# A change to a kernel

A Trainium2 kernel in raw Bass. Each change is traced through the code before it is run; then its result is given, and at the end why.

## The inputs

From the reference program:

~~~python
kernel_name = 'mk_cond_resid_d2_seqx_r4_99b236'
~~~

The reference program's inputs, by name, type and shape:

~~~text
x: float32 [32, 64, 1024]
itok_B_2_6: int32 [32]
condB_codebook: float32 [32]
L0_cond_W_gate: float32 [2752, 1024]
L0_cond_W_up: float32 [2752, 1024]
L0_cond_W_down: float32 [1024, 2752]
L0_cond_A_gate: float32 [1, 16, 16, 1024]
L0_cond_B_gate: float32 [1, 16, 2752, 16]
L0_cond_A_up: float32 [1, 16, 16, 1024]
L0_cond_B_up: float32 [1, 16, 2752, 16]
L0_cond_A_down: float32 [1, 16, 16, 2752]
L0_cond_B_down: float32 [1, 16, 1024, 16]
L1_cond_weight: float32 [1024, 1024]
L1_cond_scale_log: float32 [1024, 8, 1]
L1_cond_lora_A: float32 [64, 1024]
L1_cond_lora_B: float32 [1024, 64]
~~~

## The kernel

This version passes the check below. Parts that the changes do not touch are left out, as marked.

~~~python
import concourse.bass as bass
from concourse import mybir
from contextlib import ExitStack
F32 = mybir.dt.float32
F32R = mybir.dt.float32r
I32 = mybir.dt.int32
U8 = mybir.dt.uint8
ALU = mybir.AluOpType
ACT = mybir.ActivationFunctionType
AX = mybir.AxisListType
P = 128
BATCH, SEQ, H = 32, 64, 1024
# ... lines 13 to 20 left out
NB = 3
KT = H // P
NT = F // P
FREST = F - NT * P
FT = NT + 1
FC = 3
HT = H // P
# ... lines 28 to 38 left out
LN_B = FT + HT
# ... lines 40 to 56 left out
def build(nc, x_in, idx_in, code_in, w_in, agu_in, bgu_in, ad_in, bd_in, qw_in, slog_in, qa_in, qb_in,
          mask_gu_in, out):
    ctx = ExitStack()
    with ctx:
        def sb(name, shape, dt=F32):
            return ctx.enter_context(nc.sbuf_tensor(name, shape, dt))
        def sem(name):
            return ctx.enter_context(nc.semaphore(name))
# ... lines 65 to 67 left out
        bgu_g = dram("bgu_gathered", [NG, FT, NPAIR, 2 * RANK, 2 * P])
# ... lines 69 to 75 left out
        act_both = sb("act_both", [P, FT + NT, TG], F32R)
        act_hi, act_lo = act_both[:, 0:FT, :], act_both[:, FT:FT + NT, :]
# ... lines 78 to 81 left out
        b_stack = sb("b_stack", [P, NB, 2 * P], F32R)
        t_gu = sb("t_gu", [P, 2, NB, 2 * P], F32R)
        t_d = sb("t_d", [P, NB, 2 * P], F32R)
        t_masked = sb("t_masked", [P, TG])
        t_rounded = sb("t_rounded", [P, TG], F32R)
        mask_gu = sb("mask_gu", [P, BG // 2 + 2])
        gated = sb("gated", [P, 2, TG])
        x1 = sb("x1", [P, 2, TG])
        room = sb("room", [P, KT * TG])
        x_staged = room[:, :].rearrange("p (k n) -> p k n", k=KT)
        x_raw = x_staged[:, 0:2, :]
        q_room = room[:, 2 * TG:KT * TG].rearrange("p (b n) -> p b n", n=QW)
        q_w, q_scale, q_recip, q_value, q_out, q_delta, q_acc, q_acc2 = (q_room[:, i, :] for i in range(8))
        q_b, q_b_first = q_out, t_masked[:, 0:PIECES[0][1]]
        q_mask = sb("q_mask", [P, 6, QW], U8)
        q_a = sb("q_a", [2 * LRANK, P])
        qa_stack = sb("qa_stack", [2 * LRANK, P], F32R)
        qb_hi = sb("qb_hi", [2 * LRANK, QW], F32R)
        qb_lo = sb("qb_lo", [2 * LRANK, QW], F32R)
        code = sb("code", [P, NCODE])
        small = x_raw[:, 1, TG - NCODE:TG]
        amax = sb("amax", [P, 1])
        thr = sb("thr", [P, NCODE + 1])
        idx_raw = sb("idx_raw", [1, BATCH], I32)
        idx_f = x1[0:1, 0, TG - 2 * BATCH:TG].rearrange("p (a n) -> p a n", a=2)
        idx = sb("idx", [1, BATCH], I32)
        def f32(ap):
            return ap.bitcast(F32)
        w_first = gated[:, :, :].rearrange("p a n -> p (a n)")
        b_second = x_raw.rearrange("p a (b n) -> p (a b) n", n=2 * P)[:, 0:NB, :]
        UP0_PARTS = (slice(0, UNIT // 2), slice(UNIT // 2, UNIT))
        FIRST_PARTS = (slice(0, 2), slice(2, 4), slice(4, 6), slice(6, KT))
        e_all = x1[:, :, :].rearrange("p a n -> p (a n)").rearrange("p (b n) -> p b n", n=KT * H // P)
        e_scale, e_recip, sn, sr, sp_, s1, s2 = (e_all[:, i, :] for i in range(7))
        sx = e_scale
        def bank(name):
            return ctx.enter_context(nc.psum_tensor(name, [P, TG], F32))
        gate_ps = [bank("gate_ps0"), bank("gate_ps1")]
        up_ps = [bank("up_ps0"), bank("up_ps1")]
        t_wide = ctx.enter_context(nc.psum_tensor("t_wide", [P, 2 * TG], F32))
        t_ps = t_wide[:, 0:TG]
        out_ps = [t_wide[:, TG:2 * TG], bank("out_ps1")]
        td_ps = [t_ps, gate_ps[0]]
        code_ps = bank("code_ps")[:, 0:NCODE]
        idx_loaded, code_loaded, masks_loaded = sem("idx_loaded"), sem("code_loaded"), sem("masks_loaded")
        slog_loaded, scale_stored = sem("slog_loaded"), sem("scale_stored")
        a_gathered, b_gathered, d_gathered = sem("a_gathered"), sem("b_gathered"), sem("d_gathered")
        w_loaded = [sem("w_loaded0"), sem("w_loaded1")]
        x_loaded = [sem("x_loaded0"), sem("x_loaded1")]
        b_first_loaded = sem("b_first_loaded")
        w_first_loaded, a_first_rounded = sem("w_first_loaded"), sem("a_first_rounded")
        up_first_rounded, up_first_split = sem("up_first_rounded"), sem("up_first_split")
        zero_made, zero_rounded, t_zeroed = sem("zero_made"), sem("zero_rounded"), sem("t_zeroed")
        b_early_gathered, b_rest_gathered = sem("b_early_gathered"), sem("b_rest_gathered")
        b_second_loaded, b_second_copied = sem("b_second_loaded"), sem("b_second_copied")
        b_first_last_copied, b_second_last_copied = sem("b_first_last_copied"), sem("b_second_last_copied")
        b_loaded, q_loaded, q_ab_loaded = sem("b_loaded"), sem("q_loaded"), sem("q_ab_loaded")
        q_scale_loaded = sem("q_scale_loaded")
        q_begun = sem("q_begun")
        q_ab_rounded, q_ab_split = sem("q_ab_rounded"), sem("q_ab_split")
        x_first_loaded = [sem(f"x_first_loaded{i}") for i in range(len(FIRST_PARTS))]
        x1_loaded = sem("x1_loaded")
        exp_step = sem("exp_step")
        w_rounded, w_split = sem("w_rounded"), sem("w_split")
        x_rounded, x_split = sem("x_rounded"), sem("x_split")
        b_rounded, b_split = sem("b_rounded"), sem("b_split")
        silu_done, act_rounded = sem("silu_done"), sem("act_rounded")
        prod_done, act_split, evac_done = sem("prod_done"), sem("act_split"), sem("evac_done")
        t_masked_s, t_rounded_s, t_rest_s = sem("t_masked_s"), sem("t_rounded_s"), sem("t_rest_s")
        t_summed, t_lower = sem("t_summed"), sem("t_lower")
        t_hi_placed, t_lo_placed = sem("t_hi_placed"), sem("t_lo_placed")
        xsum_done = sem("xsum_done")
        x1_stored, x1_free = sem("x1_stored"), sem("x1_free")
# ... lines 155 to 161 stand in the diff
            return w[:, slot, :].rearrange("p (k c) -> p k c", k=KT)
        def is_ad(at):
            return U_AD <= at < U_D
        NARROW = P // 2
        R0, R1, R2, R3 = (slice(32 * j, 32 * j + 32) for j in range(4))
        LEFT, RIGHT = slice(0, P), slice(P, 2 * P)
        B_LO_ROWS, B_LO_OF = slice(P // 2, P), slice(0, NB, 2)
        def lo_hi_place(t, pair):
            return t[R2 if pair % 2 == 0 else R3, 2 * (pair // 2), LEFT if pair % 2 == 0 else RIGHT]
        def hi_lo_place(t, pair):
            return (t[R1, 0, LEFT], t[R2, 1, LEFT], t[R3, 1, RIGHT], t[R0, 2, RIGHT])[pair]
        def is_a(at):
            return U_A <= at < U_A + 2
        def a_parts(c):
            for h, w in enumerate((w_hi, w_lo)):
                tiles = by_tile(w, c % SLOTS)
                hi, lo = tiles[:, :, 0:NARROW], tiles[:, :, NARROW:P]
                if is_ad(c):
                    yield hi, lo, raw_by_tile(c, False)[:, :, h * NARROW:(h + 1) * NARROW]
                else:
                    raw = w_raw[:, c % 2, :].rearrange("p (m b c k) -> p k m b c", m=2, b=2, k=KT)[:, :, :, h, :]
                    yield (hi.rearrange("p k (m c) -> p k m c", m=2), lo.rearrange("p k (m c) -> p k m c", m=2), raw)
        t_rest, t_lower_rows = gated[0:NARROW, 0, :], gated[0:NARROW, 1, :]
        def by_pair(t, s):
            return t[:, s * HALF_TG:(s + 1) * HALF_TG].rearrange("r (s n) -> r s n", s=2)
        def by_token(t, s, m):
            return t[0:NARROW, s * HALF_TG:(s + 1) * HALF_TG].rearrange("r (s m n) -> r s m n", s=2, n=SEQ)[:, :, m, :]
        def wide(row, s):
            return t_wide[row:row + NARROW, s * TG:(s + 1) * TG].rearrange("r (s w n) -> r s w n", s=2, w=2)
        def raw_by_tile(c, last):
            raw, at = w_raw[:, c % 2, :], c if last else c % U_FFN
            if U_A <= at < U_A + 2 or is_ad(at):
                return raw.rearrange("p (c k) -> p k c", k=KT)
            return raw.rearrange("p (k c) -> p k c", k=KT)
        def loop(engine, end):
            return nc.Fori(0, end, engines=[engine.engine], hint_back_edge=True)
        block = ctx.enter_context(nc.Block())
        @block.sync
        def _(sp):
            def wait(semaphore, value):
                sp.wait_ge(semaphore, value)
                sp.nop(nofuse=True)
            def load_unit(c, half, src):
                if half is not None:
                    wait(w_split, half * 2 + (c - 1))
                sp.dma_start(w_raw[:, c % 2, :], src).then_inc(w_loaded[c % 2], 16)
            def a_gu(g, s):
                return agu_g[bass.ds(g, 1), s, :, :, :, :].rearrange("a p m b n -> (a p) (m b n)")
            def a_d(g, s):
                return ad_g[bass.ds(g, 1), s, :, :, :].rearrange("a p b n -> (a p) (b n)")
            def w_eff(o):
                return weff_d[:, :, o * P:(o + 1) * P]
            def load_x(m, j, src):
                wait(x_split, m - 1)
                sp.dma_start(x_raw[:, j % 2, :], src[:, j, :]).then_inc(x_loaded[j % 2], 16)
            def by_row(src, pairs):
                return src[:, :, pairs, :, :].rearrange("a t c r n -> r (a t c) n")
            def load_b(n, src, width):
                wait(b_split, n + 1)
                sp.dma_start(b_raw[R2, :, 0:width], by_row(src, slice(0, 3))).then_inc(b_loaded, 16)
                sp.dma_start(b_raw[R3, :, 0:width], by_row(src, slice(1, 4))).then_inc(b_loaded, 16)
                sp.dma_start(b_raw[R0, B_LO_OF, 0:width], by_row(src, slice(0, 4, 3))).then_inc(b_loaded, 16)
                sp.dma_start(b_raw[R1, B_LO_OF, 0:width], by_row(src, slice(0, 4, 3))).then_inc(b_loaded, 16)
                sp.dma_start(b_raw[0:64, 1, 0:width],
                             src[:, :, 1:3, :, :].rearrange("a t c r n -> (a t c r) n")).then_inc(b_loaded, 16)
            def adapter(g, b):
                return bass.ds(sp.value_load(idx[0:1, bass.ds(g * BG + b, 1)], min_val=0, max_val=NADAPT - 1), 1)
            def gather_a(g, s, b, one):
                sp.dma_start(agu_g[bass.ds(g, 1), bass.ds(s, 1), :, :, b, :].rearrange("a s p m n -> (a s p) m n"),
                             agu_in[one, :, :, :].rearrange("a p m n -> (a p) m n")).then_inc(a_gathered, 16)
            def gather_b(g, s, b, one, part=slice(0, FT), gathered=b_gathered):
# ... lines 233 to 283 left out
            def b_source(g, n):
                if n < FT:
                    return bgu_g[bass.ds(g, 1), n:n + 1, :, :, :]
                return bd_g[bass.ds(g, 1), n - FT:n - FT + 1, :, :, :]
            def ffn(g, last, first_group=False):
                half = g * (U_FFN // 2)
                def before(c):
                    if 41 <= c <= 5 + 2 * NT and c % 2 == 1:
                        q = (c - 5) // 2
                        load_b(g * LN_B + q, b_source(g, q), 2 * P)
                    if 52 <= c <= 73 and (c - 52) % 3 == 0:
                        n = FT + (c - 52) // 3
                        load_b(g * LN_B + n, b_source(g, n), P)
# ... lines 297 to 304 left out
                def unit(c):
# ... lines 306 to 308 left out
                    elif c < U_D:
                        load_unit(c, half, w_in[c - U_P, :, :])
                    elif c < U_FFN:
                        load_unit(c, half, w_in[c - U_P - FC, :, :])
                    elif last:
                        load_unit(c, half, w_eff(c - U_FFN))
                    elif c < U_FFN + U_A:
                        load_unit(c, half, w_in[c - U_FFN, :, :])
                    elif c < U_FFN + SLOTS:
# ... lines 318 to 320 left out
                def pairs(i):
                    for k in range(16):
                        load_unit(8 + k, half + i * 8,
                                  w_in[bass.ds(i * 16 + (8 + k - U_P), 1), :, :].rearrange("a p n -> (a p) n"))
                        if k % 2 == 0:
# ... lines 326 to 330 left out
                            load_b(g * LN_B + q,
# ... lines 332 to 338 left out
                        if first_group and i == 0 and k < BG:
                            gather_b(0, k // 4, k % 4, first[k], slice(EARLY, FT), b_rest_gathered)
# ... lines 341 to 355 left out
                if not last:
                    wait(b_gathered, (g + 1) * (16 * BG))
                    load_b((g + 1) * LN_B, b_source(g + 1, 0), 2 * P)
# ... lines 359 to 361 left out
                    load_b((g + 1) * LN_B + 1, b_source(g + 1, 1), 2 * P)
# ... lines 363 to 405 left out
        def _(pool):
# ... lines 407 to 420 left out
            nc.gpsimd.memset(f32(t_gu[:, :, :, :]), 0.0)
# ... lines 422 to 491 left out
            def finish(g, last, i):
# ... lines 493 to 496 left out
                elif not last:
# ... lines 498 to 517 left out
        def _(act):
# ... lines 519 to 531 left out
            def round_b(n, width):
                act.wait_ge(b_loaded, 16 * (5 * n - 2))
                copy(b_stack[:, :, 0:width], b_raw[:, :, 0:width]).then_inc(b_rounded, 1)
# ... lines 535 to 546 left out
            def place_hi(g, s):
                act.wait_ge(t_rounded_s, 5 * g + 2 * s + 2)
                for m in range(2):
                    source = f32(by_pair(t_rounded[32 * m:32 * m + 32, :], s))
                    t = t_gu[:, m, :, :]
# ... lines 552 to 568 left out
            def silu_pair(q, k):
                act.wait_ge(act_split, q + 1)
                nc.scalar.activation(gated[:, k % 2, :], gate_ps[k % 2][:, :], ACT.Silu).then_inc(silu_done, 1)
# ... lines 572 to 579 left out
                act.wait_ge(loaded, 16)
                for j in range(part.start, part.stop):
                    copy(x_hi[:, j, :], x_staged[:, j, :]).then_inc(x_rounded, 1)
                if part.start == 0:
                    act.wait_ge(w_loaded[1], 16)
                    for half in UP0_PARTS:
                        copy(w_hi[:, U_UP0, half], w_raw[:, U_UP0, half]).then_inc(up_first_rounded, 1)
            for c in (U_A, U_A + 1):
                act.wait_ge(w_loaded[c % 2], 16 * (1 + BG // 2))
                for hi, _, raw in a_parts(c):
                    copy(hi, raw).then_inc(a_first_rounded, 1)
                if c == U_A:
                    round_ab(0, PIECES[0][1], q_b_first)
            def opening(g, first=False):
                base, half = g * U_FFN, g * (U_FFN // 2)
                def done(v):
                    act.wait_ge(unit_done, base + (v + 1))
                done(U_G0)
                if first:
                    act.wait_ge(w_first_loaded, 16)
                    copy(w_hi[:, 0, :], w_first).then_inc(w_rounded, 4)
                    act.wait_ge(w_split, 5)
                else:
                    round_unit(4, half)
                    round_b(g * LN_B, 2 * P)
                    done(U_UP0)
                    round_unit(5, half)
                lower_gu(g, 0)
                round_gu(g, 0)
                lower_gu(g, 1)
                if first:
                    act.wait_ge(t_zeroed, 1)
                place_hi(g, 0)
                round_gu(g, 1)
                if first:
                    act.wait_ge(b_loaded, 16 * 3)
                    act.wait_ge(b_first_last_copied, 16 * 2)
                    copy(b_stack[:, :, :], b_raw[:, :, :]).then_inc(b_rounded, 1)
                place_hi(g, 1)
                if first:
                    round_unit(5, half)
                round_unit(6, half)
                act.wait_ge(lora_done, g * FT + 1)
                if first:
                    act.wait_ge(b_second_copied, 16 * 3)
                    act.wait_ge(b_second_last_copied, 16 * 2)
                    copy(b_stack[:, :, :], b_second).then_inc(b_rounded, 1)
                else:
                    round_b(g * LN_B + 1, 2 * P)
                silu_pair(g * FT, 0)
                round_act(g * FT, 0, act_hi[:, 0:1, :])
                round_unit(7, half)
            def gate_up(g, first=False):
                base, half = g * U_FFN, g * (U_FFN // 2)
                def done(v):
                    act.wait_ge(unit_done, base + (v + 1))
                def paired(q):
                    act.wait_ge(lora_done, g * FT + q + 1)
                def begin_piece(n, width):
                    act.wait_ge(setup_step, SETUP_STEPS)
                    act.wait_ge(delta_done, n + 1)
                    act.wait_ge(q_step, n * QSTEPS + QSTEPS)
                    nc.scalar.activation(q_delta[:, 0:width], t_ps[:, 0:width], ACT.Copy, scale=HALF)
                    copy(q_acc2[:, 0:width], code[:, MID:MID + 1].to_broadcast([P, width]))
                    copy(q_acc[:, 0:width], code[:, 0:1].to_broadcast([P, width])).then_inc(q_begun, 1)
                def pairs(i, at, b_first=None):
                    for k in range(8):
                        late = k == b_first
                        act.wait_ge(unit_done, base + i * 8 + (5 + k))
                        if not late:
# ... lines 650 to 664 stand in the diff
                            round_ab(g * NPIECE + i + 1, PIECES[at + 1][1])
                if first:
                    pairs(0, 0, 1)
                    with loop(act, 3) as i:
                        pairs(i + 1, 0)
                else:
                    with loop(act, 4) as i:
                        pairs(i, 0)
                pairs(4, 4, 7)
                done(44)
                round_unit(48, half)
                paired(NT)
                act.wait_ge(act_split, g * FT + NT + 1)
                nc.scalar.activation(gated[FREST:P, 1, :], gate_ps[1][0:FREST, :], ACT.Silu).then_inc(silu_done, 1)
                act.wait_ge(prod_done, g * FT + FT + BUFFERS)
                copy(act_hi[0:FREST, NT, :], gated[0:FREST, 1, :]).then_inc(act_rounded, 1)
                for v in (45, 46):
                    done(v)
                    round_unit(v + 4, half)
                done(47)
                place_d(g)
                round_unit(51, half)
            def down(g, last):
                base, half = g * U_FFN, g * (U_FFN // 2)
                for it in range(2):
                    for k in range(12):
                        if k % 3 == 2:
                            j = it * 4 + k // 3
                            act.wait_ge(x_loaded[(k // 3) % 2], 16 * (g * 4 + it * 2 + (k // 3 // 2 + 1)))
                            act.wait_ge(xsum_done, g * HT + (j + 1))
                            copy(x_hi[:, slice(j, j + 1), :], x_raw[:, (k // 3) % 2:(k // 3) % 2 + 1, :]).then_inc(x_rounded, 1)
                        act.wait_ge(unit_done, base + it * 12 + (U_D + 1 + k))
                        if k % 3 == 0:
                            round_b(g * LN_B + it * 4 + (FT + k // 3), P)
                        round_unit(52 + it * 12 + k, half, last)
                        if k == 7 and not (last and it):
                            round_ab(g * NPIECE + it + 6, PIECES[(it + 6) % NPIECE][1])
            def second(g, last):
                base, half = NG * U_FFN + g * HT, NG * (U_FFN // 2) + g * (HT // 2)
                for v in range(HT):
                    if v == HT - 1 and not last:
                        act.wait_ge(x1_loaded, g * 16 + 16)
                        for k in range(KT - 1):
                            act.wait_ge(x_used, g * (KT - 1) + (k + 1))
                            round_x1(g, k)
                    act.wait_ge(unit_done, base + (v + 1))
                    if v == HT - 1 and not last:
                        round_x1(g, v)
                    if v < HT - SLOTS or not last:
                        round_unit(SLOTS + v, half, True)
            opening(0, True)
            gate_up(0, True)
            with loop(act, NG - 1) as g:
                down(g, False)
                opening(g + 1)
                gate_up(g + 1)
            down(NG - 1, True)
            with loop(act, NG - 1) as g:
                second(g, False)
            second(NG - 1, True)
        @block.vector
        def _(dve):
            def step(n, ins):
                ins.then_inc(setup_step, 1)
                dve.wait_ge(setup_step, n)
            nc.vector.memset(x1[:, 1, :], 0.0).then_inc(zero_made, 1)
            for credited in (prod_done, act_split, evac_done):
                dve.sem_inc(credited, BUFFERS)
            dve.sem_inc(b_split, 1)
            dve.sem_inc(q_step, QSTEPS)
# ... lines 735 to 762 left out
            def split_b(n, width, raw=b_raw):
                part = (B_LO_ROWS, B_LO_OF, slice(0, width))
                dve.wait_ge(b_rounded, n + 1)
                nc.vector.tensor_tensor(b_stack[part], raw[part], f32(b_stack[part]), ALU.subtract).then_inc(b_split, 1)
# ... lines 767 to 869 left out
                add(lambda: nc.vector.tensor_tensor(acc, acc, q_scale[:, 0:width], ALU.mult),
                    before=lambda: dve.wait_ge(q_scale_loaded, n * 16 + 16))
                add(lambda: nc.vector.tensor_tensor(q_out[:, 0:width], acc, delta, ALU.add),
                    before=lambda: dve.wait_ge(piece_stored, n + 1))
                assert counted[0] == QSTEPS
                return steps
            def share(steps, k, of):
                for run in steps[len(steps) * k // of:len(steps) * (k + 1) // of]:
                    run()
            def by_half(ap):
                return ap.rearrange("p (a m n) -> p a m n", a=2, n=SEQ)
            def masks(rows):
                mask = mask_gu[rows, 0:BG // 2].rearrange("p (a m n) -> p a m n", a=1, n=1)
                return mask.to_broadcast([rows.stop - rows.start, 2, BG // 2, SEQ])
            def pair_mask():
                mask = mask_gu[0:NARROW, BG // 2:BG // 2 + 2].rearrange("p (a m n) -> p a m n", a=1, n=1)
                return mask.to_broadcast([NARROW, 2, 2, SEQ])
            def by_mask(t, s):
                return t[0:NARROW, s * HALF_TG:(s + 1) * HALF_TG].rearrange("r (s m n) -> r s m n", s=2, n=SEQ)
            def join_gu(g, s):
                dve.wait_ge(unit_done, g * U_FFN + (U_A + s + 1))
                t, parts = by_pair(t_masked[0:NARROW, :], s), wide(0, s)
                nc.vector.tensor_copy(t, parts[:, :, 1, :]).then_inc(t_summed, 1)
                dve.wait_ge(t_summed, 11 * g + 3 * s + 1)
                nc.vector.tensor_tensor(t, t, parts[:, :, 0, :], ALU.add).then_inc(t_summed, 1)
            def sum_gu(g, s):
                cols = slice(s * HALF_TG, (s + 1) * HALF_TG)
                dve.wait_ge(t_summed, 11 * g + 3 * s + 2)
                dve.wait_ge(t_lower, 4 * g + s + 1)
                nc.vector.tensor_tensor(t_rest[:, cols], t_masked[0:NARROW, cols], t_lower_rows[:, cols],
                                        ALU.add).then_inc(t_summed, 1)
                dve.wait_ge(t_summed, 11 * g + 3 * s + 3)
                nc.vector.tensor_tensor(by_mask(t_masked, s), by_mask(t_rest, s), pair_mask(), ALU.mult).then_inc(t_masked_s, 1)
            def place_lo(g, s):
                dve.wait_ge(t_masked_s, 3 * g + s + 1)
                dve.wait_ge(t_rounded_s, 5 * g + 2 * s + 2)
                for m in range(2):
                    rows = slice(32 * m, 32 * m + 32)
                    masked, rounded = by_pair(t_masked[rows, :], s), f32(by_pair(t_rounded[rows, :], s))
                    for p in range(2):
                        last = nc.vector.tensor_tensor(hi_lo_place(t_gu[:, m, :, :], 2 * s + p), masked[:, p, :],
                                                       rounded[:, p, :], ALU.subtract)
                if s == 1:
                    for p in range(2):
                        last = nc.vector.tensor_copy(lo_hi_place(t_gu[:, 1, :, :], 2 + p), rounded[:, p, :])
                last.then_inc(t_lo_placed, 1)
            def place_d(g):
                rows = slice(0, NARROW)
                for h in range(2):
                    cols = slice(h * HALF_TG, (h + 1) * HALF_TG)
                    nc.vector.tensor_copy(t_masked[rows, cols], td_ps[h][rows, HALF_TG:TG]).then_inc(t_summed, 1)
                    dve.wait_ge(t_summed, 11 * g + (2 * h + 7))
                    nc.vector.tensor_tensor(t_masked[rows, cols], t_masked[rows, cols], td_ps[h][rows, 0:HALF_TG],
                                            ALU.add).then_inc(t_summed, 1)
                dve.wait_ge(t_summed, 11 * g + 10)
                dve.wait_ge(t_lower, 4 * g + 4)
                nc.vector.tensor_tensor(t_rest, t_masked[rows, :], t_lower_rows, ALU.add).then_inc(t_summed, 1)
                dve.wait_ge(t_summed, 11 * g + 11)
                nc.vector.tensor_tensor(by_half(t_masked[rows, :]), by_half(t_rest), masks(rows),
                                        ALU.mult).then_inc(t_masked_s, 1)
                dve.wait_ge(t_masked_s, 3 * g + 3)
                dve.wait_ge(t_rounded_s, 5 * g + 5)
                nc.vector.tensor_tensor(t_masked[rows, :], t_masked[rows, :], f32(t_rounded[rows, :]),
                                        ALU.subtract).then_inc(t_rest_s, 1)
                dve.wait_ge(t_rest_s, g + 1)
                for p in range(2):
                    source = t_masked[32 * p:32 * p + 32, :].rearrange("r (s p n) -> r s p n", s=2, p=2)[:, :, p, :]
                    for s in range(2):
                        place = (t_d[R0, 0, LEFT], t_d[R2, 1, LEFT], t_d[R3, 1, RIGHT], t_d[R1, 2, RIGHT])[2 * s + p]
                        last = nc.vector.tensor_copy(place, source[:, s, :])
# ... lines 940 to 945 stand in the diff
                dve.wait_ge(act_rounded, q + 1)
                nc.vector.tensor_tensor(act_lo[:, at, :], gated[:, k % 2:k % 2 + 1, :], f32(act_hi[:, at, :]),
                                        ALU.subtract).then_inc(act_split, 1)
            def sum_x(j, at):
                nc.vector.tensor_tensor(x1[:, j % 2:j % 2 + 1, :], f32(x_hi[:, at, :]), f32(x_lo[:, at, :]),
                                        ALU.add).then_inc(xsum_done, 1)
            def residual(n, j, at):
                dve.wait_ge(x1_free, n + 1)
                sum_x(j, at)
            def evacuate(n, j, cols=slice(0, TG), of=None):
                dve.wait_ge(xsum_done, n + 1)
                nc.vector.tensor_tensor(x1[:, j % 2, cols], x1[:, j % 2, cols], (of or out_ps[j % 2])[:, cols],
                                        ALU.add).then_inc(evac_done, 1)
            def opening(g, first=False):
                base = g * U_FFN
                def done(v):
                    dve.wait_ge(unit_done, base + (v + 1))
                done(U_G0)
                if first:
                    dve.wait_ge(w_rounded, 5)
                    nc.vector.tensor_tensor(w_lo[:, 0, :], w_first, f32(w_hi[:, 0, :]), ALU.subtract).then_inc(w_split, 1)
                    dve.wait_ge(masks_loaded, 16)
                else:
                    split_unit(4, base + 4)
                    split_b(g * LN_B, 2 * P)
                    split_unit(5, base + 5)
                join_gu(g, 0)
                sum_gu(g, 0)
                join_gu(g, 1)
                if first:
                    dve.wait_ge(t_zeroed, 1)
                place_lo(g, 0)
                sum_gu(g, 1)
                place_lo(g, 1)
                if first:
                    split_b(0, 2 * P)
                    split_unit(5, base + 5)
                    dve.wait_ge(exp_step, EXP_STEPS)
                    nc.vector.reciprocal(e_recip, e_scale).then_inc(scale_ready, 1)
                split_unit(6, base + 6)
                if first:
                    dve.wait_ge(code_loaded, 16)
                    codebook(range(0, 5))
                split_b(g * LN_B + 1, 2 * P, b_second if first else b_raw)
                product(g * FT, 0)
                if first:
                    codebook(range(5, 8))
                split_act(g * FT, 0, slice(0, 1))
                if first:
                    codebook(range(8, len(chain)))
                split_unit(7, base + 7)
            def gate_up(g, first=False):
                base = g * U_FFN
                def done(v):
                    dve.wait_ge(unit_done, base + (v + 1))
                def pairs(i, at, b_first=None):
                    steps = piece_steps(g * NPIECE + i, 256, g * 5 + i)
                    for k in range(8):
                        late = k == b_first
                        if not late:
                            split_unit(8 + at * 8 + k, base + i * 8 + (8 + k))
                        if k % 2 == 1:
                            q = i * 4 + (1 + k // 2)
                            if late:
                                split_b(g * LN_B + q + 1, 2 * P)
                                product(g * FT + q, 1 + k // 2)
                                split_unit(8 + at * 8 + k, base + i * 8 + (8 + k))
                            else:
                                product(g * FT + q, 1 + k // 2)
                                split_b(g * LN_B + q + 1, 2 * P)
                            split_act(g * FT + q, 1 + k // 2, bass.ds(q, 1))
                        if not at:
                            share(steps, k, 8)
                        elif k < 6:
# ... lines 1020 to 1031 left out
                dve.wait_ge(silu_done, g * FT + 22)
                nc.vector.tensor_tensor(gated[0:FREST, 1, :], gated[FREST:P, 1, :], gate_ps[1][FREST:P, :],
                                        ALU.mult).then_inc(prod_done, 1)
                dve.wait_ge(act_rounded, g * FT + 22)
# ... lines 1036 to 1043 left out
            def down(g, last):
                base = g * U_FFN
                for it in range(2):
                    steps = piece_steps(g * NPIECE + it + 5, PIECES[5][1])
                    for k in range(12):
# ... lines 1049 to 1052 left out
                        if k % 3 == 0:
                            split_b(g * LN_B + FT + j, P)
# ... lines 1055 to 1062 left out
            def second(g, last):
                base = NG * U_FFN + g * HT
                m = (NG + 1) * KT + g * KT
                for v in range(HT):
# ... lines 1067 to 1074 left out
                    if v == HT - 1 and last:
                        evacuate(n, v, slice(0, HALF_TG))
                        dve.wait_ge(unit_done, base + (v + 2))
                        evacuate(n, v, slice(HALF_TG, TG), gate_ps[0])
# ... lines 1079 to 1095 left out
        def _(pe):
# ... lines 1097 to 1117 left out
            def x_moving(k):
                return x_hi[:, k, :], x_lo[:, k, :]
            def lora(out_tile, b_ap, t_ap, stop=True):
                for n in range(NB):
                    last = mm(out_tile[:, n * P:(n + 2) * P], b_ap[:, n, :], t_ap[:, n, :],
                              start=False, stop=stop and n == NB - 1)
                return last
            def delta(n, width, read):
                pe.wait_ge(t_masked_s, read)
                pe.wait_ge(q_ab_split, n * 2 + 2)
                pe.wait_ge(q_step, n * QSTEPS + 1)
                mm(t_ps[:, 0:width], qa_stack[:, :], qb_hi[:, 0:width], start=True, stop=False)
                mm(t_ps[:, 0:width], qa_stack[:, :], qb_lo[:, 0:width], start=False, stop=True).then_inc(delta_done, 1)
            def gate(base, c, q, k):
                pe.wait_ge(w_split, base + c + 1)
                pe.wait_ge(prod_done, q + 1)
                unit(c % SLOTS, gate_ps[k % 2][:, :], x_moving).then_inc(unit_done, 1)
            def up(base, c, k):
                pe.wait_ge(w_split, base + c + 1)
                unit(c % SLOTS, up_ps[k % 2][:, :], x_moving).then_inc(unit_done, 1)
            def lora_pair(k, n_b):
                pe.wait_ge(b_split, n_b + 2)
                lora(gate_ps[k % 2], b_stack[:, :, 0:P], t_gu[:, 0, :, :])
                lora(up_ps[k % 2], b_stack[:, :, P:2 * P], t_gu[:, 1, :, :]).then_inc(lora_done, 1)
            def first_units():
                for at in range(0, KT, 2):
                    tiles = [(k, slice(k * P, (k + 1) * P)) for k in range(at, at + 2)]
                    for c, out_ap in ((U_G0, gate_ps[0]), (U_UP0, up_ps[0])):
                        if c == U_G0:
                            pe.wait_ge(w_rounded, 1)
                        else:
                            pe.wait_ge(up_first_rounded, 1 + at // (KT // 2))
                        for k, cols in tiles:
                            pe.wait_ge(x_rounded, k + 1)
                            mm(out_ap[:, :], w_hi[:, c, cols], x_hi[:, k, :], start=k == 0, stop=False)
                        if c == U_UP0 and at < KT // 2:
                            pe.wait_ge(up_first_split, 1)
                        else:
                            pe.wait_ge(w_split, c + 1)
                        for k, cols in tiles:
                            mm(out_ap[:, :], w_lo[:, c, cols], x_hi[:, k, :], start=False, stop=False)
                        for k, cols in tiles:
                            pe.wait_ge(x_split, k + 1)
                            last = mm(out_ap[:, :], w_hi[:, c, cols], x_lo[:, k, :], start=False, stop=False)
                        if at == KT - 2:
                            last.then_inc(unit_done, 1)
            def next_units(g):
                base = g * U_FFN
                pe.wait_ge(w_split, base + (U_G0 + 1))
                pe.wait_ge(prod_done, g * FT + 1)
                unit(U_G0 % SLOTS, gate_ps[0][:, :], x_moving,
                     wait=lambda k: pe.wait_ge(x_split, g * KT + (k + 1))).then_inc(unit_done, 1)
                up(base, U_UP0, 0)
            def ffn(g, last_group):
                base = g * U_FFN
                pe.wait_ge(evac_done, g * HT + 1)
                for s in range(2):
                    pe.wait_ge(w_split, base + (U_A + s + 1))
                    for h, w in enumerate((w_hi, w_lo)):
                        pair = 2 * s + h
                        for k in range(KT):
                            last = mm(t_wide[:, pair * 2 * P:(pair + 1) * 2 * P], w[:, U_A + s, k * P:(k + 1) * P],
                                      x_both[:, :, k, pair * P:(pair + 1) * P], start=k == 0, stop=k == KT - 1)
                    last.then_inc(unit_done, 1)
                gate(base, 4, g * FT + 1, 1)
                pe.wait_ge(t_hi_placed, 3 * g + 2)
                pe.wait_ge(t_lo_placed, 3 * g + 2)
                lora_pair(0, g * LN_B)
                with loop(pe, 5) as i:
                    for k in range(8):
# ... lines 1188 to 1198 stand in the diff
                def act_moving(t):
                    return act_hi[:, t, :], act_lo[:, t, :]
                pe.wait_ge(prod_done, g * FT + (NT + BUFFERS))
                for s in range(FC):
                    c = U_AD + s
                    pe.wait_ge(w_split, base + c + 1)
                    for k in range(min(KT, FT - s * KT)):
                        t = s * KT + k
                        pe.wait_ge(act_split, g * FT + (t + 1 + BUFFERS))
                        tile = slice(k * P, (k + 1) * P)
                        for h, w in enumerate((w_hi, w_lo)):
                            cols = slice(h * HALF_TG, (h + 1) * HALF_TG)
                            if t < NT:
                                last = mm(td_ps[h][:, :], w[:, c % SLOTS, tile], act_both[:, t:t + FT + 1:FT, cols],
                                          start=t == 0, stop=False)
                            else:
                                last = mm(td_ps[h][:, 0:HALF_TG], w[:, c % SLOTS, tile], act_hi[:, NT, cols],
                                          start=False, stop=True)
                    last.then_inc(unit_done, 1)
                with loop(pe, 2) as it:
                    for k in range(12):
                        c = U_D + k
                        jj = k // 3
                        s = k % 3
                        n = g * HT + it * 4 + jj
                        pe.wait_ge(w_split, base + it * 12 + (c + 1))
                        if s == 0:
                            pe.wait_ge(evac_done, n + 1)
                        last = unit(c % SLOTS, out_ps[jj % 2][:, :], lambda k: act_moving(s * KT + k), start=s == 0,
                                    tiles=min(KT, NT - s * KT))
                        if s == 2:
                            last = stacked(out_ps[jj % 2][:, :], c % SLOTS, NT - s * KT)
                            if k == 2:
                                pe.wait_ge(t_hi_placed, 3 * g + 3)
                                pe.wait_ge(t_lo_placed, 3 * g + 3)
                            pe.wait_ge(b_split, g * LN_B + it * 4 + (FT + jj + 2))
                            last = lora(out_ps[jj % 2], b_stack[:, :, 0:P], t_d[:, :, :])
                        last.then_inc(unit_done, 1)
                        if k == 1:
                            delta(g * NPIECE + it + 5, PIECES[5][1], 3 * g + 3)
                if not last_group:
                    next_units(g + 1)
            def second(g, last):
                base = NG * U_FFN + g * HT
                for o in range(HT):
                    pe.wait_ge(w_split, base + o + 1)
                    pe.wait_ge(evac_done, g * HT + (NG * HT + o + 1))
                    def wait(k):
                        pe.wait_ge(x_split, NG * KT + g * KT + (k + 1))
                    def mark(k, last):
                        if k < KT - 1:
                            last.then_inc(x_used, 1)
                    if last and o == HT - 1:
                        for h in range(2):
                            cols = slice(h * HALF_TG, (h + 1) * HALF_TG)
                            unit(o % SLOTS, (out_ps[o % 2], gate_ps[0])[h][:, cols], lambda k: (x_hi[:, k, cols], x_lo[:, k, cols]),
                                 stop=True).then_inc(unit_done, 1)
                    else:
                        unit(o % SLOTS, out_ps[o % 2][:, :], x_moving, stop=True, wait=wait if o == 0 else None,
                             mark=mark if o == HT - 1 else None).then_inc(unit_done, 1)
            pe.wait_ge(zero_rounded, 1)
            for _ in range(WARM):
                mm(out_ps[1][:, :], t_rounded[:, 0:P], t_rounded[:, :], start=True, stop=True)
            first_units()
            with loop(pe, NG - 1) as g:
                ffn(g, False)
            ffn(NG - 1, True)
            with loop(pe, NG - 1) as g:
                second(g, False)
            second(NG - 1, True)
def kernel(**inputs):
# ... lines 1270 to 1279 left out
    w_gate, w_up, w_down = (np.asarray(inputs[f"L0_cond_W_{n}"]) for n in ("gate", "up", "down"))
    a_gate, a_up, a_down = (np.asarray(inputs[f"L0_cond_A_{n}"])[0] for n in ("gate", "up", "down"))
    b_gate, b_up, b_down = (np.asarray(inputs[f"L0_cond_B_{n}"])[0] for n in ("gate", "up", "down"))
    whole = NT * P
    FP = FC * KT * P
    gate, up = tiles(w_gate[:whole], KT, NT), tiles(w_up[:whole], KT, NT)
# ... lines 1286 to 1289 left out
    units = np.concatenate([np.stack([gate, up], 1).reshape(2 * NT, P, UNIT), rest.reshape(1, P, UNIT),
# ... lines 1291 to 1296 left out
    bgu = np.stack(side, 2).reshape(NADAPT, RANK, 2, FT, P).transpose(0, 3, 1, 2, 4)
# ... lines 1298 to 1303 left out
    arrays = {
# ... lines 1305 to 1309 left out
        "bgu_in": bgu.reshape(NADAPT, FT, RANK, 2 * P),
# ... lines 1311 to 1327 left out
~~~

## The check

Each version is built for the chip and then run in the instruction-level simulator with its race detector on. The run must end, and the outputs must be finite and agree with the reference within bounds. A version can fail by a data race, a semaphore race, a deadlock, NaN or inf, wrong values, a read of memory that it has not written, or a refusal by the build. The simulator fills memory that was never written with NaN and refuses most reads of bytes that still belong to an earlier tile.

## Change 1, to the kernel above

~~~diff
--- before.py
+++ after.py
@@ -155,7 +155,7 @@
         out_stored = [sem("out_stored0"), sem("out_stored1")]
         out_rest_stored = sem("out_rest_stored")
         unit_done, x_used, delta_done = sem("unit_done"), sem("x_used"), sem("delta_done")
-        lora_done = sem("lora_done")
+        lora_done, gate_lora_done = sem("lora_done"), sem("gate_lora_done")
         q_step, weff_stored, piece_stored = sem("q_step"), sem("weff_stored"), sem("piece_stored")
         setup_step, idx_ready, scale_ready = sem("setup_step"), sem("idx_ready"), sem("scale_ready")
         def by_tile(w, slot):
@@ -650,15 +650,19 @@
                             round_unit(8 + at * 8 + k, half + (i - at) * 4)
                         if k == 0:
                             begin_piece(g * NPIECE + i, 256)
+                        elif k % 2 == 0:
+                            act.wait_ge(gate_lora_done, g * 15 + i * 3 + k // 2)
+                            silu_pair(g * FT + (i * 4 + (1 + k // 2)), 1 + k // 2)
                         if k % 2 == 1:
                             q = i * 4 + (1 + k // 2)
                             paired(q)
                             if late:
                                 round_b(g * LN_B + q + 1, 2 * P)
-                                silu_pair(g * FT + q, 1 + k // 2)
+                            if k == 1:
+                                silu_pair(g * FT + q, 1)
+                            if late:
                                 round_unit(8 + at * 8 + k, half + (i - at) * 4)
                             else:
-                                silu_pair(g * FT + q, 1 + k // 2)
                                 round_b(g * LN_B + q + 1, 2 * P)
                             round_act(g * FT + q, 1 + k // 2, act_hi[:, bass.ds(q, 1), :])
                         if k == 4:
@@ -940,6 +944,7 @@
                 last.then_inc(t_lo_placed, 1)
             def product(q, k):
                 dve.wait_ge(silu_done, q + 1)
+                dve.wait_ge(lora_done, q + 1)
                 nc.vector.tensor_tensor(gated[:, k % 2, :], gated[:, k % 2, :], up_ps[k % 2][:, :],
                                         ALU.mult).then_inc(prod_done, 1)
             def split_act(q, k, at):
@@ -1188,11 +1193,17 @@
                         if k == 0:
                             delta(g * NPIECE + i, 256, 3 * g + 2)
                         q = i * 4 + (1 + k // 2)
-                        if k % 2 == 0:
+                        if k == 0:
+                            up(base + i * 8, 5, 1)
+                            lora_pair(1, g * LN_B + q)
+                        elif k % 2 == 0:
                             up(base + i * 8, 5 + k, 1 + k // 2)
-                            lora_pair(1 + k // 2, g * LN_B + q)
+                            lora(up_ps[(1 + k // 2) % 2], b_stack[:, :, P:2 * P], t_gu[:, 1, :, :]).then_inc(lora_done, 1)
                         else:
                             gate(base + i * 8, 5 + k, g * FT + q + 1, 2 + k // 2)
+                            if k < 7:
+                                pe.wait_ge(b_split, g * LN_B + q + 3)
+                                lora(gate_ps[k // 2 % 2], b_stack[:, :, 0:P], t_gu[:, 0, :, :]).then_inc(gate_lora_done, 1)
                 pe.wait_ge(b_split, g * LN_B + FT + 1)
                 lora(gate_ps[1], b_stack[:, :, 0:P], t_gu[:, 0, :, :], stop=False)
                 lora(gate_ps[1], b_stack[:, :, P:2 * P], t_gu[:, 1, :, :]).then_inc(lora_done, 1)
~~~

### Trace

1. Hunks in order.
 - `gate_lora_done` is a new semaphore.
 - ACT `pairs`: at k = 2, 4, 6 it waits `gate_lora_done` and runs `silu_pair`. At odd k only k == 1 keeps its Silu. The late branches are split around it.
 - DVE `product`: adds a wait on `lora_done` ≥ q+1 before reading `up_ps`.
 - PE loop: k = 0 keeps `lora_pair`. At k = 2, 4, 6 only the up half of the adapter product is issued. At k = 1, 3, 5 the gate half follows `gate`, behind a `b_split` wait.

2. Tile numbers and banks. In trip i, PE k = 1 has q = 4i+1, and `gate(..., g*FT+q+1, 2+k//2)` builds tile 4i+2 in `gate_ps[0]`. The new lora writes `gate_ps[k // 2 % 2]` = `gate_ps[0]`. k = 3 gives tile 4i+3 and bank 1 on both. k = 5 gives tile 4i+4 and bank 0 on both. At k = 7, tile 4i+5 goes to bank 1 with no gate lora. The next trip's k = 0 calls `lora_pair(1, ...)`, whose gate half is bank 1. After the fifth trip, tile 21 gets its lora from the unchanged code on `gate_ps[1]`. Each gate accumulation receives its lora exactly once.

3. Does the gate lora read the right B? `split_b(n)` brings `b_split` to n+2, because of the initial `dve.sem_inc(b_split, 1)`. Tile q+1 therefore needs g*LN_B+q+3, which is what is waited on. For g=0, i=0, k=1 that is 4, or n = 2. For i=4, k=5 it is q = 19, value 22, n = 20. These match.

4. Does the up lora at k even still find its B after its own wait was dropped? PE has already passed `b_split` for that tile at the previous k. The overwrite `round_b(g * LN_B + q + 1, ...)` sits behind `paired(q)`, that is `lora_done` ≥ g*FT+q+1. That increment is on the last matmul of the up half, issued after the gate half. The Trainium skill's TensorE page says MATMULs start and complete in program order, so it covers both halves.

5. `lora_done` count: one in the opening, 4 × 5 in the loop, one after, so 22 = FT. At k = 2 the increment reaches g*FT+4i+3, matching `paired` for q = 4i+2. `gate_lora_done` gains 3 per trip and 15 per group. ACT waits g*15 + 3i + k//2: first 1, 2, 3; i=2 gives 7, 8, 9; the last trip gives 13, 14, 15; group 1 starts at 16. ACT covers i = 0, 1..3, 4 in the first group and 0..3, 4 in later ones, agreeing with PE's five trips. One engine increments it in order, so no other increment can meet the wait.

6. ACT's Silu arguments: k = 2 gives tile 4i+2 and parameter 2 (bank 0). k = 4 gives tile 4i+3, bank 1. k = 6 gives tile 4i+4, bank 0. k = 1 gives tile 4i+1, bank 1. `silu_done` still rises in tile order, so `product`'s q+1 stays exact. In `pairs(4, 4, 7)` at k = 7 the Silu of tile 20 already ran at k = 6, and `round_b` then `round_unit` remain. In `pairs(0, 0, 1)` at k = 1 the order round_b, silu, round_unit is the old one.

7. Can the early Silu overwrite `gated` while it is in use? `silu_pair(q)` waits `act_split` ≥ q+1, and with the credit of 2 this means tile q-2 is split. Its split followed `act_rounded` and its product, closing every reader of that half.

8. Can DVE read `up_ps` too early? Silu no longer implies that the up half is complete: at k = 2 ACT may finish while PE still writes `up_ps[0]`. The line `dve.wait_ge(lora_done, q + 1)` closes it. In the opening, `product(g * FT, 0)` waits g*FT+1, which ACT's path required already.

9. PSUM reuse: `gate` for tile q+1 waits `prod_done` ≥ g*FT+q+2, hence product q-1, which follows that tile's Silu and reads its up bank. `gate_ps` and `up_ps` are separate banks, so ACT reading `gate_ps[0]` while PE writes `up_ps[0]` does not collide. The Silu reads only after `gate_lora_done`, and PE's next write, to the other gate bank, is disjoint.

10. Does PE stalling at k odd close a cycle? Trip at k = 1: PE completes unit 6 and waits for B of tile 2. ACT k = 1 needs `unit_done` base+8i+6 (unit 5, done), `lora_done` of tile 1 (given at k = 0), then Silu 1 and `round_b(2)`. DVE k = 1 does split_unit, product 1 and split_b(2). None needs unit 7. ACT's `round_b(2)` already stood ahead of its k = 2 work, so the B load cannot depend on that. ACT k = 2 needs unit 6, incremented before PE's wait, then `gate_lora_done`, which DVE k = 1 frees. k = 3 and k = 5 repeat this.

11. Late trips: DVE runs `split_b` before `product`, and ACT runs `round_b` first, so B becomes ready even sooner. At ACT k = 6 in the last trip, PE k = 5 needs B of tile 20, rounded at ACT k = 5. The `round_ab` at k = 4 now stands after Silu of tile 4i+3, whose gate lora needs DVE's k = 3 work. DVE's split of the ab operands is in left-out lines; nothing printed puts it before that.

12. Operands: the new matmuls reuse the F32R slices and PSUM tiles of `lora_pair`, so no new form arises. One more semaphore should still fit the 256 on the core, of which some are reserved, judging by the printed list.

13. The riskiest new access is `product` reading `up_ps` after an early Silu, closed by the added `lora_done` wait. The next is the early read of `b_stack`, closed by `b_split` q+3. Counts match on first, middle and last trips, and no cycle appears. The forecast is that it passes, with small doubt from the unprinted DVE and SP lines.

Verdict before the run: it passes the check (chance of passing: 90 in 100).

### Result

The version passed the check. It also gave the right result on a Trainium2 chip.

## Why change 1 passed

A near version failed with a data race:

~~~text
PsumBankConflict: PSUM bank conflict (core 0): DVE READ(up_ps0) and the earlier PE WRITE(up_ps0) both use PSUM bank 2, partitions 0-31, and nothing orders them: the earlier instruction is PE instruction #209 and engine DVE is only synchronized with PE instructions through #206.
Prior Instruction I-8633 :  PE Matmult out=[dt.float32@up_ps0_set+256:[[512, 128], [1, 256]]] in=[dt.float32r@t_gu_set+1280:[[1536, 128], [1, 256]], dt.float32r@b_stack_set+640:[[768, 128], [1, 128]]] start_tensor_calc=False stop_tensor_calc=True tile_size=(128, 128) tile_position=(0, 0)  update:S[lora_done]++1
[cut]
~~~

From that version to this one:

~~~diff
--- before.py
+++ after.py
@@ -945,4 +945,5 @@
             def product(q, k):
                 dve.wait_ge(silu_done, q + 1)
+                dve.wait_ge(lora_done, q + 1)
                 nc.vector.tensor_tensor(gated[:, k % 2, :], gated[:, k % 2, :], up_ps[k % 2][:, :],
                                         ALU.mult).then_inc(prod_done, 1)
~~~

The most fragile place is DVE's read of `up_ps` in `product`. Before the change, ACT ran Silu for tile q only after `paired(q)`, so `silu_done` also implied a finished up half. Now Silu at k = 2, 4, 6 waits for `gate_lora_done` in place of `lora_done`. PE raises that before `up(base + i * 8, 5 + k, 1 + k // 2)` and the up adapter product. The added `dve.wait_ge(lora_done, q + 1)` restores the order, because that increment sits on the last up matmul.

The near version lacks exactly this line. Its message names PE #209, with `update:S[lora_done]++1`, writing `up_ps0_set+256` from `b_stack_set+640` and `t_gu_set+1280`. That is the n = 2 matmul of the up-half `lora`. DVE was ordered only through #206, so all three matmuls of that `lora` were unordered with the read. The DVE reader is likely `product` of an even tile, which DVE runs at its k = 3 or 7 (PE writes that up half at k = 2 or 6), since `up_ps[0]` is named.

The deciding rule, that different engines on one PSUM bank and quadrant must be ordered, comes from the message. The Trainium skill's PSUM page adds that the chip does not arbitrate such accesses.

The trace in hindsight. The forecast was right. Step 8 decided it: it found that Silu no longer implies the up half and quoted the wait that closes this. Step 9 has one false phrase: "PE's next write, to the other gate bank". After the gate half at k = 1, PE's next write is `up` into `up_ps[0]`; only its next gate write goes to the other gate bank. The disjointness conclusion stands. The counts recompute: `lora_done` 1 + 20 + 1 = 22, `gate_lora_done` 15 per group, `b_split` 22 for n = 20. Step 11 rested partly on left-out DVE lines, and step 12 on the printed semaphores. The pass settles the cycle doubt for the simulator; the chip result was also right.

To carry over. When a consumer's start is moved ahead of part of a producer's work, check every later reader that relied on that consumer's semaphore for the part now unfinished, and find its own wait on the producer.
